# A change to a kernel

A Trainium2 kernel in raw Bass. Each change is traced through the code before it is run; then its result is given, and at the end why.

## The inputs

The reference program's inputs, by name, type and shape:

~~~text
x: float32 [16, 512, 128]
adj: float32 [512, 512]
L0_gnn_alpha_train: float32 [512]
L0_gnn_w: float32 [128, 128]
L0_gnn_d: float32 [128]
L0_gnn_fc_in_w: float32 [128, 128]
L0_gnn_fc_in_b: float32 [128]
L1_gnn_W1: float32 [128, 128]
L1_gnn_b1: float32 [128]
L1_gnn_W2: float32 [128, 128]
L1_gnn_b2: float32 [128]
~~~

## The kernel

This version passes the check below. Parts that the changes do not touch are left out, as marked.

~~~python
import numpy as np
import concourse.bass as bass
from concourse import mybir
from contextlib import ExitStack
F32 = mybir.dt.float32
ALU = mybir.AluOpType
ACT = mybir.ActivationFunctionType
AX = mybir.AxisListType
P = 128
N = 512
T = N // P
D = 128
B = 16
C = B * D
STEPS = 8
DT = 1.0 / STEPS
LEAF = 16
LEVELS = [32, 64, 128, 256, 512]
EPS = 2.0 ** -24
LN_EPS = 1e-5
TINY = 1e-34
BIG = 1024.0
CHUNKS = 24
SWEEPS = 4
SMALLEST = 1e-17
CHAIN = 4
UNROLL = 4
NEWTON = 9
INV = 7
# ... lines 30 to 54 left out
class Chain:
    def __init__(self, eng, sem):
        self.eng, self.sem, self.n = eng, sem, 0
    def __call__(self, ins):
        self.post(ins)
        self.sync()
    def post(self, ins):
        ins.then_inc(self.sem, 1)
        self.n += 1
    def sync(self):
        self.eng.wait_ge(self.sem, self.n)
    def restart(self):
        self.sync()
        self.eng.sem_clear(self.sem)
        self.n = 0
def take(eng, sem):
    eng.wait_ge(sem, 1)
    eng.sem_clear(sem)
def wide(ap, n):
    return ap.unsqueeze(2).broadcast_to([ap.shape[0], ap.shape[1], n])
def eig_gnn(nc, x, adj, alpha, w, d, fcw, fcb, W1, b1, W2, b2, consts, out, stop=99):
    ctx = ExitStack()
    with ctx:
        def sb(name, shape):
            return ctx.enter_context(nc.sbuf_tensor(name, shape, F32))
        def sem(name):
            return ctx.enter_context(nc.semaphore(name))
        ps = [ctx.enter_context(nc.psum_tensor(f"ps{i}", [P, N], F32)) for i in range(8)]
        ident = sb("ident", [P, P + 1])
        iota = sb("iota", [P, N])
        step = sb("step", [P, 2 * N])
# ... lines 86 to 91 left out
        before = sb("before", [P, T, N])
# ... lines 93 to 111 left out
        A = sb("A", [P, T, N])
        AsT = sb("AsT", [P, T, N])
        U = sb("U", [P, T, N])
        m1 = sb("m1", [P, T, N])
        m2 = sb("m2", [P, T, N])
        m3 = sb("m3", [P, T, N])
        drow = sb("drow", [P, N])
        erow = sb("erow", [P, N + 2])
        am = sb("am", [P, N + 8])
        qrow = sb("qrow", [P, N])
        small = sb("small", [P, 64])
        NL = N // LEAF
# ... lines 124 to 141 left out
        Vt = sb("Vt", [P, T, N])
        lam = sb("lam", [P, T])
        junk = sb("junk", [P, N])
        junk_a = sb("junk_a", [P, N])
# ... lines 146 to 161 left out
        s_col = sem("s_col")
        s_p = sem("s_p")
        s_row = sem("s_row")
        s_am = sem("s_am")
        s_xn = sem("s_xn")
        s_n2 = sem("s_n2")
        s_nrm = sem("s_nrm")
        s_au = sem("s_au")
        s_tv = sem("s_tv")
# ... lines 171 to 259 left out
        split = ctx.enter_context(nc.sbuf_tensor("split", [P, 4, 2 * T], BF16))
# ... lines 261 to 268 left out
        NPART = 3
        m1w = m1[:, :, :].rearrange("p t n -> p (t n)")
        lnv = sb("lnv", [P, 4, B])
        WG, WN, WNt, WX = (before[:, i, :].rearrange("p (a b) -> p a b", a=T) for i in range(T))
        WXt, WB, WBt, WS1 = (notafter[:, i, :].rearrange("p (a b) -> p a b", a=T) for i in range(T))
        WS2 = junk_a[:, :].rearrange("p (a b) -> p a b", a=T)
        WX1, WX2 = WG[:, :, :].rearrange("p a b -> p (a b)"), WN[:, :, :].rearrange("p a b -> p (a b)")
        feat = [m3[:, 0, :], m3[:, 1, :]]
        hid = [m3[:, 2, :], m3[:, 3, :]]
        def windows(b):
            wl = max(b, P)
            return [(w, wl, range(w // P, (w + wl) // P)) for w in range(0, N, wl)]
        def window(b, j):
            wl = max(b, P)
            w0 = j * P // wl * wl
            return slice(w0, w0 + wl)
        def while_leaves_left(eng, more, ready, sweep, after=None):
            left = eng.alloc_register("leaves_left")
            eng.wait_ge(ready, 1)
            eng.sem_clear(ready)
            with eng.Fori(0, CHUNKS):
                eng.reg_load(left, more[0:1, 0:1].bitcast(mybir.dt.int32))
                with eng.If_ne(left, 0):
                    with eng.Fori(0, SWEEPS):
                        sweep()
                    if after:
                        after()
                    take(eng, ready)
        am2 = Vt[:, :, :].rearrange("p t n -> p (t n)")[:, 0:N + 8]
        XN, AL, N2, NRM, NZ, SG, BETA, DLT, NDL, H2, R2, S, NKAP, NR2, INZ, RN = (small[:, i:i + 1] for i in range(16))
        QN = small[:, 24:25]
        ucol, ucol0, pcol, qc, qc2, uc2, acol, xcol, anext = (c4[:, i, :] for i in (0, 1, 2, 3, 4, 5, 6, 7, 8))
        @block.sync
        def _(sp):
            sp.dma_start(m1[:, :, :], adj.rearrange("(j p) n -> p j n", p=P)).then_inc(ld_adj, 16)
            n = 0
            for dst, name in ((ident[:, :], "c_ident"), (step[:, :], "c_step"), (iota[:, :], "c_iota"),
                              (leafsel[:, :], "c_leaf"), (base4[:, :, :], "c_base"), (own[:, :, :], "c_own"),
                              (sib[:, :, :], "c_sib"), (upper[:, :], "c_upper"), (lower[:, :], "c_lower"),
                              (eye[:, :, :], "c_eye"), (before[:, :, :], "c_before"), (notafter[:, :, :], "c_notafter")):
                src = consts[name]
                if len(dst.shape) == 3:
                    src = src.rearrange("p (a b) -> p a b", a=dst.shape[1])
                sp.dma_start(dst, src).then_inc(ld_c, 16)
            sp.dma_start(al4[:, :], alpha.rearrange("(j p) -> p j", p=P), allow_slow_non_contiguous=True).then_inc(ld_w, 16)
            for dst, src in ((dcol, d), (b1col, b1)):
                sp.dma_start(dst[:, :], src.rearrange("(p o) -> p o", o=1)).then_inc(ld_w, 16)
            for dst, src in ((fcb_r, fcb), (b2_r, b2)):
                sp.dma_start(dst[:, :], src.partition_broadcast(P)).then_inc(ld_w, 16)
            for dst, src in ((wmat, w), (fcw_s, fcw), (W1s, W1), (W2s, W2)):
                sp.dma_start(dst[:, :], src).then_inc(ld_w, 16)
            for j in range(T):
                sp.dma_start(xs[:, j, :].rearrange("p (b d) -> p b d", b=B),
                             x[:, j * P:(j + 1) * P, :].rearrange("b p d -> p b d")).then_inc(ld_x, 16)
            sp.wait_ge(s_adjfree, 2)
            sp.dma_start(m1[:, :, :], consts["c_below"].rearrange("p (a b) -> p a b", a=T)).then_inc(ld_t, 16)
            sp.dma_start(m2[:, :, :], consts["c_next"].rearrange("p (a b) -> p a b", a=T)).then_inc(ld_t, 16)
            if stop <= 2:
                sp.wait_ge(s_tri, 1)
                return
            sp.wait_ge(s_leaf, 1)
            sp.wait_ge(s_vz, 1)
            sp.wait_ge(s_zdone, 1)
            per = P // LEAF
            for b in range(NL):
                p0 = (b % per) * LEAF
                sp.dma_start(Vt[p0:p0 + LEAF, b // per, b * LEAF:(b + 1) * LEAF], Zq[b:b + 1, :, :]).then_inc(s_v, 16)
            for j in range(T):
                sp.dma_start(lam[:, j:j + 1], lamq[j * per:(j + 1) * per, :]).then_inc(s_v, 16)
            if stop <= 3:
                sp.wait_ge(s_v, 16 * (NL + T))
                return
            if stop <= 4:
                sp.wait_ge(s_vn, len(LEVELS))
                return
            for m in range(T):
                sp.wait_ge(s_y, m + 1)
                sp.dma_start(out[:, m * P:(m + 1) * P, :].rearrange("b p d -> p b d"),
                             xs[:, m, :].rearrange("p (b d) -> p b d", b=B)).then_inc(s_out, 16)
            sp.wait_ge(s_out, 16 * T)
        @block.tensor
        def _(pe):
# ... lines 351 to 358 left out
            for m in range(T):
# ... lines 360 to 362 left out
                last.then_inc(s_at, 1)
            def spread(bank, column, t=0):
                for j in range(t, T):
                    last = nc.tensor.transpose(bank[:, j * P:(j + 1) * P], column[:, j:j + 1].broadcast_to([P, P]),
                                               ident[:, 0:P])
                return last
            def spread_column(t):
                take(pe, s_col)
                spread(ps[0], acol, t).then_inc(s_row, 1)
            def spread_product(t):
                take(pe, s_p)
                spread(ps[1], pcol, t).then_inc(s_au, 1)
            pe.wait_ge(s_dg, 1)
            spread(ps[0], c4[:, 10, :]).then_inc(s_dr, 1)
# ... lines 377 to 417 left out
            pe.wait_ge(s_xe0, 2 * B)
            def euler(grp, piece):
                m, i = piece // 4, piece % 4
                if piece == 0:
# ... lines 422 to 449 left out
            def count_left():
                take(pe, s_left)
                nc.tensor.matmul(ps[0][0:1, 0:1], qs[:, 8:9], ones[0:NL, 0:1], start=True, stop=True).then_inc(s_leftp, 1)
# ... lines 453 to 596 left out
        def _(pool):
            if stop <= 2:
                return
            z = Chain(pool, s_z)
            ts, tt = nc.gpsimd.tensor_scalar, nc.gpsimd.tensor_tensor
            nc.gpsimd.memset(zt[:, :, :], 0.0).then_inc(s_rotd, 1)
            def sweep():
                take(pool, s_rot)
                for i in range(LEAF - 2, -1, -1):
                    sn, cs = rots[:, i, 0:1], rots[:, i, 1:2]
                    z.post(ts(zt[:, 0, :], Zq[:, i + 1, :], cs, None, ALU.mult))
                    z.post(ts(zt[:, 1, :], Zq[:, i, :], sn, None, ALU.mult))
                    z.post(ts(zt[:, 2, :], Zq[:, i, :], cs, None, ALU.mult))
                    z(ts(zt[:, 3, :], Zq[:, i + 1, :], sn, None, ALU.mult))
                    z.post(tt(Zq[:, i + 1, :], zt[:, 0, :], zt[:, 1, :], ALU.add))
                    z(tt(Zq[:, i, :], zt[:, 2, :], zt[:, 3, :], ALU.subtract))
                z.restart()
                nc.gpsimd.tensor_copy(zt[:, 0, 0:1], zt[:, 1, 0:1]).then_inc(s_rotd, 1)
            while_leaves_left(pool, more_g, s_moreg, sweep)
            nc.gpsimd.tensor_copy(zt[:, 2, 0:1], zt[:, 3, 0:1]).then_inc(s_zdone, 1)
        @block.scalar
        def _(act):
            def layernorm_scalar(done):
                for j in range(T):
                    act.wait_ge(s_lnc, done + j + 1)
                    nc.scalar.activation(m1w[:, :], hT[:, j * C:(j + 1) * C] if done else h[:, j, :],
                                         ACT.Square).then_inc(s_lnq, 1)
                    act.wait_ge(s_lnv, done + j + 1)
                    nc.scalar.activation(lnv[:, 1, :], lnv[:, 0, :], ACT.Sqrt).then_inc(s_lns, 1)
            act.wait_ge(s_dsq, 1)
            nc.scalar.activation(c4[:, 9, :], c4[:, 8, :], ACT.Sqrt).then_inc(s_sq, 1)
            def householder(t, odd):
                row_k = (am, am2)[odd]
                take(act, s_am)
                nc.scalar.activation(junk_a[:, t * P:N], row_k[:, t * P:N], ACT.Square, accum_out=XN).then_inc(s_xn, 1)
                take(act, s_n2)
                nc.scalar.activation(NRM, N2, ACT.Sqrt).then_inc(s_nrm, 1)
            act.wait_ge(ld_w, 16 * 9)
            nc.scalar.activation(c4[:, 13, :], al4[:, :], ACT.Exp, scale=-1.0).then_inc(s_exp, 1)
            act.wait_ge(s_ast, 1)
            for m in range(T):
                last = nc.scalar.activation(AsT[:, m, :], ps[1 + m][:, :], ACT.Copy)
            last.then_inc(s_at2, 1)
            for n in range(2 * B):
                b = n % B
                if n == 2 * B - 1:
                    nc.scalar.activation(junk_a[:, 0:1], ones[:, 0:1], ACT.Copy).then_inc(s_et, 1)
                act.wait_ge(s_xt0, n + 1)
                nc.scalar.activation(hT[:, b * N:(b + 1) * N], ps[2 + b % 4][:, :], ACT.Copy).then_inc(s_xe0, 1)
            def store_state(grp, piece):
                if piece % 4 == 3:
                    take(act, s_tb)
                    b = ((grp - 1) % 4) * 4 + piece // 4
                    nc.scalar.activation(hT[:, b * N:(b + 1) * N], ps[6 + (piece // 4) % 2][:, :],
                                         ACT.Copy).then_inc(s_et, 1)
                if piece == 15:
                    take(act, s_mb)
                    for m in range(T):
                        last = nc.scalar.activation(h[:, m, grp * N:(grp + 1) * N], ps[2 + m][:, :], ACT.Copy)
                    last.then_inc(s_eh, 1)
            for t in range(T):
                with act.Fori(0, 2):
                    for grp in range(4):
                        for piece in range(16):
                            householder(t, piece % 2)
                            store_state(grp, piece)
            layernorm_scalar(0)
            if stop <= 2:
                return
            def sweep():
                take(act, s_q1)
                nc.scalar.activation(qs[:, 1:2], qs[:, 0:1], ACT.Sqrt).then_inc(s_q1r, 1)
                for i in range(LEAF - 2, -1, -1):
                    take(act, s_qr)
                    nc.scalar.activation(qr[:, 1, i:i + 1], qr[:, 0, i:i + 1], ACT.Sqrt).then_inc(s_qrr, 1)
                    if i == LEAF - 8:
                        take(act, s_q2)
                        nc.scalar.activation(qs[:, 3:4], qs[:, 2:3], ACT.Sqrt).then_inc(s_q2r, 1)
            while_leaves_left(act, more_a, s_morea, sweep)
            if stop <= 3:
                return
            for li, b in enumerate(LEVELS):
                act.wait_ge(s_zzq, li + 1)
                nc.scalar.activation(rows[9][:, 1:N + 1], rows[4][:, 1:N + 1], ACT.Sqrt).then_inc(s_tau, 1)
                act.wait_ge(s_btp, li + 1)
                for i in range(T):
                    win = window(b, i)
                    last = nc.scalar.activation(m3[:, i, win], ps[i][:, win], ACT.Copy)
                last.then_inc(s_bt, 1)
                act.wait_ge(s_xq, li + 1)
# ... lines 687 to 693 left out
                for j in range(T):
                    win = window(b, j)
                    last = nc.scalar.activation(Vt[:, j, win], ps[j][:, win], ACT.Copy)
                last.then_inc(s_vn, 1)
            if stop <= 4:
# ... lines 699 to 719 left out
        def _(dve):
# ... lines 721 to 736 left out
            c(nc.vector.tensor_scalar(pos, deg, 0.0, None, ALU.is_gt))
            nc.vector.tensor_scalar(dmx, deg, TINY, None, ALU.max).then_inc(s_dsq, 1)
            dve.wait_ge(s_sq, 1)
            c(nc.vector.reciprocal(dis, dsq))
# ... lines 741 to 766 left out
            dve.wait_ge(s_as, 1)
            nc.vector.tensor_copy(junk[:, 0:1], ones[:, 0:1]).then_inc(s_adjfree, 2)
            dve.wait_ge(ld_w, 16 * 9)
            c(nc.vector.tensor_scalar(dcol[:, :], dcol[:, :], 0.0, 1.0, ALU.max, ALU.min))
            dve.wait_ge(s_wt, 1)
            c.post(nc.vector.tensor_copy(wT[:, :], ps[6][:, 0:P]))
# ... lines 773 to 786 left out
                                                 op0=ALU.mult, op1=ALU.add))
            for n in range(B):
                j, grp = n % T, n // T
                dve.wait_ge(s_h0, n + 1)
                nc.vector.tensor_tensor(h[:, j, grp * N:(grp + 1) * N].rearrange("p (b d) -> p b d", b=4),
                                        ps[2 + n % 4][:, :].rearrange("p (b d) -> p b d", b=4),
                                        fcb_r[:, :].unsqueeze(1).broadcast_to([P, 4, D]), ALU.add).then_inc(s_he0, 1)
            nc.vector.tensor_copy(junk[:, 0:1], ones[:, 0:1]).then_inc(s_eh, 1)
            dve.wait_ge(ld_t, 32)
            h_ = Chain(dve, s_tv)
            stt, ts, tt = nc.vector.scalar_tensor_tensor, nc.vector.tensor_scalar, nc.vector.tensor_tensor
            column = lambda tab, t, k: tab[:, t:T, bass.ds(k, 1)].rearrange("p j o -> p (j o)")
            def householder(t, kk, odd, last=False):
                c0 = P * t
                k = c0 + kk
                nk = k if last else k + 1
                u_row, u_before = ((am, am2), (am2, am))[odd]
                w = slice(c0, N)
                on = slice(t, T)
                def update_q(j):
                    h_.post(stt(out=A[:, j, w], in0=qrow[:, w], scalar=uc2[:, j:j + 1], in1=A[:, j, w],
                                op0=ALU.mult, op1=ALU.add))
                def update_u(j):
                    if j < T:
                        h_.post(stt(out=A[:, j, w], in0=u_before[:, w], scalar=qc2[:, j:j + 1], in1=A[:, j, w],
                                    op0=ALU.mult, op1=ALU.add))
                def product(j):
                    if j < T:
                        h_.post(stt(out=m3[:, j, w], in0=A[:, j, w], scalar=1.0, in1=u_row[:, w],
                                    op0=ALU.mult, op1=ALU.mult, accum_out=xcol[:, j:j + 1]))
                for j in range(t, T):
                    update_q(j)
                take(dve, s_row)
                tt(u_row[:, w], ps[0][:, w], step[:, bass.ds(N - 2 - kk, N - c0)], ALU.mult).then_inc(s_am, 1)
                h_.post(nc.vector.tensor_copy(drow[:, bass.ds(k, 1)], ps[0][:, bass.ds(k, 1)]))
                h_.post(nc.vector.tensor_copy(AL, ps[0][:, bass.ds(nk, 1)]))
                h_(tt(ucol0[:, on], acol[:, on], column(m1, t, k), ALU.mult))
                update_u(t)
                h_.post(ts(SG, AL, 0.0, -1.0, ALU.is_ge, ALU.mult))
                update_u(t + 1)
                take(dve, s_xn)
                h_(stt(out=H2, in0=AL, scalar=AL, in1=XN, op0=ALU.mult, op1=ALU.add))
                ts(N2, H2, TINY, None, ALU.max).then_inc(s_n2, 1)
                update_u(t + 2)
                update_u(t + 3)
                h_.post(ts(NZ, XN, 0.0, None, ALU.is_gt))
                h_(ts(INZ, XN, 0.0, None, ALU.is_equal))
                product(t)
                take(dve, s_nrm)
                h_(nc.vector.reciprocal(RN, NRM))
                product(t + 1)
                h_(stt(out=RN, in0=RN, scalar=N2, in1=NRM, op0=ALU.mult, op1=ALU.add))
                product(t + 2)
                h_(stt(out=BETA, in0=SG, scalar=0.5, in1=RN, op0=ALU.add, op1=ALU.mult))
                product(t + 3)
                h_(stt(out=DLT, in0=BETA, scalar=AL, in1=NZ, op0=ALU.subtract, op1=ALU.mult))
                h_(ts(NDL, DLT, -1.0, None, ALU.mult))
                stt(out=pcol[:, on], in0=column(A, t, nk), scalar=NDL, in1=xcol[:, on],
                    op0=ALU.mult, op1=ALU.add).then_inc(s_p, 1)
                h_.post(nc.vector.tensor_copy(u_row[:, bass.ds(k + 1, 1)], NDL))
                h_.post(stt(out=H2, in0=DLT, scalar=DLT, in1=XN, op0=ALU.mult, op1=ALU.add))
                h_.post(stt(out=ucol[:, on], in0=column(m2, t, k), scalar=NDL, in1=ucol0[:, on],
                            op0=ALU.mult, op1=ALU.add))
                h_(tt(erow[:, bass.ds(k, 1)], AL, DLT, ALU.add))
                h_.post(nc.vector.tensor_copy(column(U, t, k), ucol[:, on]))
                h_(tt(H2, H2, INZ, ALU.add))
                h_(nc.vector.reciprocal(R2, H2))
                h_(ts(NR2, R2, -2.0, None, ALU.mult))
                h_.post(ts(uc2[:, on], ucol[:, on], NR2, None, ALU.mult))
                take(dve, s_au)
                h_(stt(out=junk[:, w], in0=ps[1][:, w], scalar=1.0, in1=u_row[:, w],
                       op0=ALU.mult, op1=ALU.mult, accum_out=S))
                h_(ts(NKAP, S, R2, -1.0, ALU.mult, ALU.mult))
                h_.post(stt(out=qc[:, on], in0=ucol[:, on], scalar=NKAP, in1=pcol[:, on], op0=ALU.mult, op1=ALU.add))
                if last:
                    h_.restart()
                    return
                h_(stt(out=QN, in0=NDL, scalar=NKAP, in1=ps[1][:, bass.ds(k + 1, 1)], op0=ALU.mult, op1=ALU.add))
                h_.post(ts(qc2[:, on], qc[:, on], NR2, None, ALU.mult))
                h_(stt(out=anext[:, on], in0=uc2[:, on], scalar=QN, in1=column(A, t, k + 1), op0=ALU.mult, op1=ALU.add))
                stt(out=acol[:, on], in0=qc2[:, on], scalar=NDL, in1=anext[:, on],
                    op0=ALU.mult, op1=ALU.add).then_inc(s_col, 1)
                h_(stt(out=qrow[:, w], in0=u_row[:, w], scalar=NKAP, in1=ps[1][:, w], op0=ALU.mult, op1=ALU.add))
            for blank in (qrow[:, :], am2, uc2, qc2, acol):
                h_.post(nc.vector.memset(blank, 0.0))
            h_(nc.vector.tensor_copy(anext, column(A, 0, 0)))
            h_.restart()
            nc.vector.tensor_copy(acol, anext).then_inc(s_col, 1)
            for t in range(T):
                with dve.Fori(0, P if t < T - 1 else P - UNROLL, UNROLL) as kk:
                    for n in range(UNROLL):
                        householder(t, kk + n, n % 2)
                    h_.restart()
            for n in range(UNROLL):
                householder(T - 1, P - UNROLL + n, n % 2, n == UNROLL - 1)
            h_(nc.vector.memset(erow[:, N - 1:N + 2], 0.0))
            nc.vector.tensor_copy(junk[:, 0:1], ones[:, 0:1]).then_inc(s_tri, 1)
            if stop <= 2:
                return
            ln = Chain(dve, s_ln)
            per_batch = lambda ap: ap.rearrange("p (b d) -> p b d", b=B)
            def layernorm(j, done, a, b, centred, result):
                mean, var, sd = lnv[:, 2, :], lnv[:, 0, :], lnv[:, 1, :]
                if b is not None:
                    ln(nc.vector.tensor_tensor(centred, a, b, ALU.add))
                ln(nc.vector.tensor_reduce(mean, per_batch(centred), AX.X, ALU.add))
                ln(nc.vector.tensor_scalar(mean, mean, 1.0 / D, None, ALU.mult))
# ... lines 894 to 899 left out
                dve.wait_ge(s_lns, done + j + 1)
                ln(nc.vector.reciprocal(lnv[:, 3, :], sd))
                return nc.vector.tensor_tensor(per_batch(result), per_batch(centred), wide(lnv[:, 3, :], D), ALU.mult)
            dve.wait_ge(s_eh, 1)
            for j in range(T):
                ln(layernorm(j, 0, xs[:, j, :], h[:, j, :], h[:, j, :], xs[:, j, :]))
            q = Chain(dve, s_q)
            def magnitude(out, x):
                return nc.vector.scalar_tensor_tensor(out=out, in0=x, scalar=-1.0, in1=x, op0=ALU.mult, op1=ALU.max)
            U32 = mybir.dt.uint32
            R = NL
            nc.vector.memset(Vt[:, :, :], 0.0).then_inc(s_vz, 1)
            ae, dleaf, eleaf = m3[:, 0, :], m3[:, 1, :], m3[:, 2, :]
            q(magnitude(ae, erow[:, 0:N]))
            q.post(nc.vector.tensor_copy(dleaf, drow[:, :]))
            q(nc.vector.tensor_copy(eleaf, erow[:, 0:N]))
            q.post(nc.vector.memset(eleaf[:, LEAF - 1::LEAF], 0.0))
            q(nc.vector.tensor_tensor(dleaf[:, LEAF - 1:N - LEAF:LEAF], dleaf[:, LEAF - 1:N - LEAF:LEAF],
# ... lines 918 to 928 left out
            LEFT, REV, FWD, RF = S1(8), S1(9), S1(10), S1(11)
# ... lines 930 to 932 left out
            D_, E_ = Dq[:, 0:LEAF], Eq[:, 0:LEAF]
# ... lines 934 to 944 left out
            W_ = lambda i: qw[:, i, :]
# ... lines 946 to 948 left out
            V_ = lambda i: qr[:, i, 0:LEAF]
            at = lambda tab, i: qr[:, tab, i:i + 1]
            X, ROOT, RI, U_, NSG, MAG, TT, FF, PP, GT, BM, GG, EM, SE, INJ, ER = range(16)
# ... lines 952 to 965 left out
            def picked(acc, arr, onehot, scratch):
                q.post(stt(out=scratch, in0=arr, scalar=1.0, in1=onehot, op0=ALU.mult, op1=ALU.mult, accum_out=acc))
# ... lines 968 to 972 left out
            def two_by_two(n):
# ... lines 974 to 999 left out
                elif n == 6:
                    ts(S1(2), HN, TINY, None, ALU.max).then_inc(s_q2, 1)
                    q.post(tt(RZ, RZ, RT1, ALU.add))
                    q.post(ts(SC, CS, 0.0, 2.0, ALU.is_ge, ALU.mult))
# ... lines 1004 to 1038 left out
            def rotation(i):
# ... lines 1040 to 1056 left out
                SIN, COS = qraw[:, i, 0:1], qraw[:, i, 1:2]
# ... lines 1058 to 1070 left out
            def sweep():
# ... lines 1072 to 1097 left out
                q(tt(SG1, DIF, EL, ALU.mult))
                ts(S1(0), S1(0), TINY, None, ALU.max).then_inc(s_q1, 1)
                q.post(ts(SG1, SG1, 0.0, 2.0, ALU.is_ge, ALU.mult))
                q.post(ts(SG2, SG2, -1.0, None, ALU.add))
# ... lines 1102 to 1139 left out
            def count_left():
                nc.vector.tensor_copy(S1(62), S1(61)).then_inc(s_left, 1)
                take(dve, s_leftp)
                nc.vector.tensor_copy(more_a[:, :], ps[0][0:1, 0:1]).then_inc(s_morea, 1)
                nc.vector.tensor_copy(more_g[:, :], ps[0][0:1, 0:1]).then_inc(s_moreg, 1)
                nc.vector.tensor_copy(more_p[:, :], ps[0][0:1, 0:1]).then_inc(s_morep, 1)
                nc.vector.tensor_copy(more_d[:, :], ps[0][0:1, 0:1]).then_inc(s_mored, 1)
# ... lines 1147 to 1151 left out
            L = lambda i: lanes[:, i, :]
# ... lines 1153 to 1156 left out
            def own_value(dst, src):
                for j in range(T):
                    g.post(stt(out=junk[:, j * P:(j + 1) * P], in0=src[:, j * P:(j + 1) * P], scalar=1.0,
                               in1=ident[:, 0:P], op0=ALU.mult, op1=ALU.mult, accum_out=dst[:, j:j + 1]))
                g.sync()
            sg, ae2, u = qrow, am[:, 0:N], U_row
            ORG = small[:, 20:21]
            OWN, LOWOWN, OWNPEN = own_m[:, 0, :], own_m[:, 1, :], own_m[:, 2, :]
# ... lines 1165 to 1177 left out
            for li, b in enumerate(LEVELS):
# ... lines 1179 to 1192 left out
                g.sync()
                nc.vector.tensor_copy(small[:, 23:24], small[:, 22:23]).then_inc(s_z1, 1)
                dve.wait_ge(s_zr, li + 1)
                bl, bz, tol, tol2 = blk(0), blk(1), blk(2), blk(3)
# ... lines 1197 to 1240 left out
                g(ts(split[:, 3, 0:T], key4, BIG / 2, None, ALU.is_ge))
                nc.vector.tensor_copy(small[:, 23:24], small[:, 22:23]).then_inc(s_par, 1)
                dve.wait_ge(s_sr, li + 1)
                zs, ds, z2, zz, w, fl, cc, pv, tau = (row(i) for i in (0, 1, 2, 4, 5, 6, 7, 8, 9))
# ... lines 1245 to 1257 left out
                for n in range(CHAIN + 1):
# ... lines 1259 to 1276 left out
                    g(tt(fl, t1, pv, ALU.mult))
                nc.vector.tensor_copy(small[:, 23:24], small[:, 22:23]).then_inc(s_zzq, 1)
                dve.wait_ge(s_tau, li + 1)
                zsig, nss = row(5), row(8)
# ... lines 1281 to 1292 left out
                for r in range(T):
# ... lines 1294 to 1299 left out
                    g(tt(m2[:, r, most], m2[:, r, most], prod[:, most], ALU.subtract))
                nc.vector.tensor_copy(small[:, 23:24], small[:, 22:23]).then_inc(s_bm, 1)
                dall = row(12)
                g.post(tt(t1, after_of(7), after_of(7), ALU.mult))
# ... lines 1304 to 1309 left out
                g(tt(t1, t1, after_of(6), ALU.mult))
                g.post(tt(dall, t1, dp, ALU.add))
                g(tt(kp, kp, t2, ALU.mult))
                zf2, pen, dpen = row(2), row(3), row(4)
                g(tt(zsig, zsig, kp, ALU.mult))
                g.post(ts(pen, kp, -BIG, BIG, ALU.mult, ALU.add))
                if b < P:
                    tiles = lambda r: r.rearrange("p (q t) -> p q t", t=P)
                    over = lambda m: m.unsqueeze(1).broadcast_to([P, T, P])
                    g(tt(tiles(zsig), tiles(zsig), over(own[:, li, :]), ALU.mult))
                    g.post(tt(tiles(pen), tiles(pen), over(OWNPEN), ALU.add))
                g(tt(zf2, zsig, zsig, ALU.mult))
                g(tt(dpen, dall, pen, ALU.add))
                d4, act4, rho4, s24, nxt4 = (L(i) for i in range(9, 14))
                own_value(d4, dall)
                own_value(act4, kp)
                if b < P:
                    g(nc.vector.tensor_copy(each(t1), wide(rho, b)))
                    own_value(rho4, t1)
                else:
                    for j in range(T):
                        q_ = j * P // b
                        g.post(nc.vector.tensor_copy(rho4[:, j:j + 1], ae2[:, q_ * b + b // 2 - 1:q_ * b + b // 2]))
                for j in range(T):
                    win = window(b, j)
                    g.post(nc.vector.tensor_reduce(s24[:, j:j + 1], zf2[:, win], AX.X, ALU.add))
                    g(tt(m1[:, j, win], dpen[:, win], notafter[:, j, win], ALU.add))
                    g(nc.vector.tensor_reduce(nxt4[:, j:j + 1], m1[:, j, win], AX.X, ALU.min))
                last4, nlast, g4, h4, org4, t4, lo, hi, gR, gL = (L(i) for i in range(14, 24))
                F, Fp, a_, bb, H, Hp, neg, npos, q16, x1 = (L(i) for i in (24, 25, 26, 27, 28, 29, 30, 31, 32, 33))
                right, nright, nact, sum1, sum2 = (L(i) for i in range(34, 39))
                g(ts(last4, nxt4, BIG / 2, None, ALU.is_gt))
                g.post(ts(nlast, last4, -1.0, 1.0, ALU.mult, ALU.add))
                g(tt(g4, nxt4, d4, ALU.subtract))
                g.post(tt(x1, rho4, s24, ALU.mult))
                g(tt(g4, g4, nlast, ALU.mult))
                g.post(ts(nact, act4, -1.0, 1.0, ALU.mult, ALU.add))
                g(tt(x1, x1, last4, ALU.mult))
                g(tt(g4, g4, x1, ALU.add))
                g(tt(g4, g4, act4, ALU.mult))
                g(tt(g4, g4, nact, ALU.add))
                g(ts(h4, g4, 0.5, None, ALU.mult))
                wl = max(b, P)
                Dm = A[:, :, 0:wl]
                Rm = inv[:, :, 0:wl]
                def shifted(origin):
                    for j in range(T):
                        win = window(b, j)
                        g.post(stt(out=Dm[:, j, :], in0=dall[:, win], scalar=origin[:, j:j + 1], in1=pen[:, win],
                                   op0=ALU.subtract, op1=ALU.add))
                    g.sync()
                def secular(at, slope):
                    g(tt(Rm, Dm, wide(at, wl), ALU.subtract))
                    g(nc.vector.reciprocal(Rm, Rm))
                    for j in range(T):
                        g.post(stt(out=m2w[:, j, 0:wl], in0=Rm[:, j, :], scalar=1.0, in1=zf2[:, window(b, j)],
                                   op0=ALU.mult, op1=ALU.mult, accum_out=sum1[:, j:j + 1]))
                    g.sync()
                    if slope:
                        for j in range(T):
                            g.post(stt(out=m1[:, j, 0:wl], in0=Rm[:, j, :], scalar=1.0, in1=m2w[:, j, 0:wl],
                                       op0=ALU.mult, op1=ALU.mult, accum_out=sum2[:, j:j + 1]))
                        g.sync()
                        g.post(tt(Fp, sum2, rho4, ALU.mult))
                    g(tt(F, sum1, rho4, ALU.mult))
                    g(ts(F, F, 1.0, None, ALU.add))
                shifted(d4)
                secular(h4, False)
                g(ts(neg, F, 0.0, None, ALU.is_lt))
                g(tt(x1, nlast, act4, ALU.mult))
                g(tt(right, neg, x1, ALU.mult))
                g.post(ts(nright, right, -1.0, 1.0, ALU.mult, ALU.add))
                g(tt(neg, neg, right, ALU.subtract))
                g.post(tt(org4, right, nxt4, ALU.mult))
                g(tt(x1, nright, d4, ALU.mult))
                g.post(tt(org4, org4, x1, ALU.add))
                g(tt(neg, neg, right, ALU.subtract))
                g.post(tt(gR, right, g4, ALU.mult))
                g.post(tt(gL, nright, g4, ALU.mult))
                g(tt(lo, h4, neg, ALU.mult))
                g.post(tt(hi, lo, h4, ALU.add))
                g(stt(out=t4, in0=h4, scalar=0.5, in1=lo, op0=ALU.mult, op1=ALU.add))
                shifted(org4)
                for n in range(NEWTON):
                    secular(t4, True)
# ... lines 1395 to 1400 left out
                    g.post(tt(H, a_, bb, ALU.mult))
                    g(tt(x1, a_, nlast, ALU.mult))
                    g.post(tt(Fp, Fp, H, ALU.mult))
                    g(tt(x1, bb, x1, ALU.subtract))
                    g.post(tt(H, H, F, ALU.mult))
                    g(tt(x1, x1, F, ALU.mult))
                    g(tt(Hp, x1, Fp, ALU.add))
                    g.post(nc.vector.copy_predicated(lo, neg.bitcast(U32), t4))
                    g(nc.vector.reciprocal(Hp, Hp))
                    g.post(nc.vector.copy_predicated(hi, npos.bitcast(U32), t4))
                    g(tt(x1, H, Hp, ALU.mult))
                    g(tt(q16, hi, lo, ALU.subtract))
                    g.post(ts(q16, q16, 1.0 / 16, None, ALU.mult))
                    g(tt(x1, t4, x1, ALU.subtract))
                    g.post(tt(neg, q16, neg, ALU.mult))
                    g(tt(npos, q16, npos, ALU.mult))
                    g.post(tt(neg, hi, neg, ALU.subtract))
                    g(tt(npos, lo, npos, ALU.add))
                    g(tt(x1, x1, neg, ALU.min))
                    g(tt(t4, x1, npos, ALU.max))
                g(tt(x1, t4, act4, ALU.mult))
                g.post(tt(lam[:, :], org4, x1, ALU.add))
                g(stt(out=x1, in0=nact, scalar=BIG / 3, in1=x1, op0=ALU.mult, op1=ALU.add))
                g(tt(Rm, Dm, wide(x1, wl), ALU.subtract))
                g(nc.vector.reciprocal(Rm, Rm))
                for j in range(T):
                    win = window(b, j)
                    g(tt(m1[:, j, win], Rm[:, j, :], zsig[:, win], ALU.mult))
                    g.post(stt(out=m2w[:, j, 0:wl], in0=m1[:, j, win], scalar=1.0, in1=m1[:, j, win],
                               op0=ALU.mult, op1=ALU.mult, accum_out=sum1[:, j:j + 1]))
                g.sync()
                ts(L(29), sum1, TINY, None, ALU.max).then_inc(s_xq, 1)
                dve.wait_ge(s_xs, li + 1)
                g(nc.vector.reciprocal(sum2, L(30)))
                g(tt(sum2, sum2, act4, ALU.mult))
                for j in range(T):
                    win = window(b, j)
                    mine = slice(j * P, (j + 1) * P)
                    g(ts(m1[:, j, win], m1[:, j, win], sum2[:, j:j + 1], None, ALU.mult))
                    g(stt(out=m1[:, j, mine], in0=ident[:, 0:P], scalar=nact[:, j:j + 1], in1=m1[:, j, mine],
                          op0=ALU.mult, op1=ALU.add))
                nc.vector.tensor_copy(small[:, 23:24], small[:, 22:23]).then_inc(s_x, 1)
            if stop <= 4:
                return
            dve.wait_ge(s_vn, len(LEVELS))
            dve.wait_ge(s_wyp, 1)
# ... lines 1447 to 1449 left out
            for grp in range(T):
                g.post(stt(out=junk[:, grp * P:(grp + 1) * P], in0=ps[4][:, grp * P:(grp + 1) * P], scalar=1.0, in1=ident[:, 0:P],
                           op0=ALU.mult, op1=ALU.mult, accum_out=dg4[:, grp:grp + 1]))
            g.post(tt(WN, bank(4), four(upper[:, :]), ALU.mult))
            g(tt(WNt, bank(4), four(lower[:, :]), ALU.mult))
            g(ts(iv4, dg4, 0.0, None, ALU.is_equal))
            g(stt(out=iv4, in0=dg4, scalar=0.5, in1=iv4, op0=ALU.mult, op1=ALU.add))
            g(nc.vector.reciprocal(iv4, iv4))
            for grp in range(T):
                g.post(ts(WX[:, grp, :], ident[:, 0:P], iv4[:, grp:grp + 1], None, ALU.mult))
                g.post(ts(WXt[:, grp, :], ident[:, 0:P], iv4[:, grp:grp + 1], None, ALU.mult))
            g.restart()
            with dve.Fori(0, INV) as s:
# ... lines 1463 to 1471 left out
                g.restart()
            nc.vector.tensor_copy(small[:, 23:24], small[:, 22:23]).then_inc(s_wyi, 1)
            for n, grp in enumerate(reversed(range(T))):
                dve.wait_ge(s_q3, n + 1)
# ... lines 1476 to 1496 left out
_INS = ["x", "adj", "L0_gnn_alpha_train", "L0_gnn_w", "L0_gnn_d", "L0_gnn_fc_in_w", "L0_gnn_fc_in_b",
        "L1_gnn_W1", "L1_gnn_b1", "L1_gnn_W2", "L1_gnn_b2"]
STOP = 99
def kernel(**inputs):
# ... lines 1501 to 1504 left out
    for name in _INS:
        a = np.ascontiguousarray(inputs[name])
        arrays[f"in_{name}"] = a
        args.append(nc.dram_tensor(f"in_{name}", a.shape, mybir.dt.from_np(a.dtype), kind="ExternalInput").ap())
    for name, table in shape_constants().items():
        a = np.ascontiguousarray(table, dtype=np.float32)
        arrays[name] = a
        consts[name] = nc.dram_tensor(name, a.shape, F32, kind="ExternalInput").ap()
    out = nc.dram_tensor("out_0", (B, N, D), F32, kind="ExternalOutput").ap()
# ... lines 1514 to 1517 left out
~~~

## The check

Each version is built for the chip and then run in the instruction-level simulator with its race detector on. The run must end, and the outputs must be finite and agree with the reference within bounds. A version can fail by a data race, a semaphore race, a deadlock, NaN or inf, wrong values, a read of memory that it has not written, or a refusal by the build. The simulator fills memory that was never written with NaN and refuses most reads of bytes that still belong to an earlier tile.

## Change 1, to the kernel above

~~~diff
--- before.py
+++ after.py
@@ -294,9 +294,8 @@
                     if after:
                         after()
                     take(eng, ready)
-        am2 = Vt[:, :, :].rearrange("p t n -> p (t n)")[:, 0:N + 8]
         XN, AL, N2, NRM, NZ, SG, BETA, DLT, NDL, H2, R2, S, NKAP, NR2, INZ, RN = (small[:, i:i + 1] for i in range(16))
-        QN = small[:, 24:25]
+        KAP, AL2, XNI = (small[:, i:i + 1] for i in (24, 25, 26))
         ucol, ucol0, pcol, qc, qc2, uc2, acol, xcol, anext = (c4[:, i, :] for i in (0, 1, 2, 3, 4, 5, 6, 7, 8))
         @block.sync
         def _(sp):
@@ -625,10 +624,9 @@
                     nc.scalar.activation(lnv[:, 1, :], lnv[:, 0, :], ACT.Sqrt).then_inc(s_lns, 1)
             act.wait_ge(s_dsq, 1)
             nc.scalar.activation(c4[:, 9, :], c4[:, 8, :], ACT.Sqrt).then_inc(s_sq, 1)
-            def householder(t, odd):
-                row_k = (am, am2)[odd]
+            def householder(t):
                 take(act, s_am)
-                nc.scalar.activation(junk_a[:, t * P:N], row_k[:, t * P:N], ACT.Square, accum_out=XN).then_inc(s_xn, 1)
+                nc.scalar.activation(junk_a[:, t * P:N], am[:, t * P:N], ACT.Square, accum_out=XN).then_inc(s_xn, 1)
                 take(act, s_n2)
                 nc.scalar.activation(NRM, N2, ACT.Sqrt).then_inc(s_nrm, 1)
             act.wait_ge(ld_w, 16 * 9)
@@ -658,7 +656,7 @@
                 with act.Fori(0, 2):
                     for grp in range(4):
                         for piece in range(16):
-                            householder(t, piece % 2)
+                            householder(t)
                             store_state(grp, piece)
             layernorm_scalar(0)
             if stop <= 2:
@@ -796,89 +794,89 @@
             h_ = Chain(dve, s_tv)
             stt, ts, tt = nc.vector.scalar_tensor_tensor, nc.vector.tensor_scalar, nc.vector.tensor_tensor
             column = lambda tab, t, k: tab[:, t:T, bass.ds(k, 1)].rearrange("p j o -> p (j o)")
-            def householder(t, kk, odd, last=False):
-                c0 = P * t
-                k = c0 + kk
+            def householder(w0, kk, last=False):
+                t = w0 // P
+                k = w0 + kk
                 nk = k if last else k + 1
-                u_row, u_before = ((am, am2), (am2, am))[odd]
-                w = slice(c0, N)
+                w = slice(w0, N)
                 on = slice(t, T)
-                def update_q(j):
-                    h_.post(stt(out=A[:, j, w], in0=qrow[:, w], scalar=uc2[:, j:j + 1], in1=A[:, j, w],
-                                op0=ALU.mult, op1=ALU.add))
-                def update_u(j):
-                    if j < T:
-                        h_.post(stt(out=A[:, j, w], in0=u_before[:, w], scalar=qc2[:, j:j + 1], in1=A[:, j, w],
-                                    op0=ALU.mult, op1=ALU.add))
                 def product(j):
                     if j < T:
-                        h_.post(stt(out=m3[:, j, w], in0=A[:, j, w], scalar=1.0, in1=u_row[:, w],
+                        h_.post(stt(out=m3[:, j, w], in0=A[:, j, w], scalar=1.0, in1=am[:, w],
                                     op0=ALU.mult, op1=ALU.mult, accum_out=xcol[:, j:j + 1]))
-                for j in range(t, T):
-                    update_q(j)
+                def update_p(j):
+                    if j < T:
+                        h_.post(stt(out=A[:, j, w], in0=ps[1][:, w], scalar=uc2[:, j:j + 1], in1=A[:, j, w],
+                                    op0=ALU.mult, op1=ALU.add))
                 take(dve, s_row)
-                tt(u_row[:, w], ps[0][:, w], step[:, bass.ds(N - 2 - kk, N - c0)], ALU.mult).then_inc(s_am, 1)
-                h_.post(nc.vector.tensor_copy(drow[:, bass.ds(k, 1)], ps[0][:, bass.ds(k, 1)]))
+                h_.post(tt(am[:, w], ps[0][:, w], step[:, bass.ds(N - 2 - kk, N - w0)], ALU.mult))
                 h_.post(nc.vector.tensor_copy(AL, ps[0][:, bass.ds(nk, 1)]))
-                h_(tt(ucol0[:, on], acol[:, on], column(m1, t, k), ALU.mult))
-                update_u(t)
-                h_.post(ts(SG, AL, 0.0, -1.0, ALU.is_ge, ALU.mult))
-                update_u(t + 1)
+                h_(nc.vector.tensor_copy(drow[:, bass.ds(k, 1)], ps[0][:, bass.ds(k, 1)]))
+                tt(ucol0[:, on], acol[:, on], column(m1, t, k), ALU.mult).then_inc(s_am, 1)
+                h_.post(ts(AL2, AL, AL, TINY, ALU.mult, ALU.max))
+                h_.post(ts(SG, AL, 0.0, 0.5, ALU.is_ge, ALU.subtract))
+                product(t)
+                product(t + 1)
                 take(dve, s_xn)
-                h_(stt(out=H2, in0=AL, scalar=AL, in1=XN, op0=ALU.mult, op1=ALU.add))
-                ts(N2, H2, TINY, None, ALU.max).then_inc(s_n2, 1)
-                update_u(t + 2)
-                update_u(t + 3)
+                h_.sync()
+                tt(N2, AL2, XN, ALU.add).then_inc(s_n2, 1)
+                product(t + 2)
                 h_.post(ts(NZ, XN, 0.0, None, ALU.is_gt))
-                h_(ts(INZ, XN, 0.0, None, ALU.is_equal))
-                product(t)
+                h_(stt(out=XNI, in0=XN, scalar=0.0, in1=XN, op0=ALU.is_equal, op1=ALU.add))
                 take(dve, s_nrm)
-                h_(nc.vector.reciprocal(RN, NRM))
-                product(t + 1)
+                h_.post(nc.vector.reciprocal(RN, NRM))
+                product(t + 3)
+                h_.sync()
                 h_(stt(out=RN, in0=RN, scalar=N2, in1=NRM, op0=ALU.mult, op1=ALU.add))
-                product(t + 2)
-                h_(stt(out=BETA, in0=SG, scalar=0.5, in1=RN, op0=ALU.add, op1=ALU.mult))
-                product(t + 3)
-                h_(stt(out=DLT, in0=BETA, scalar=AL, in1=NZ, op0=ALU.subtract, op1=ALU.mult))
-                h_(ts(NDL, DLT, -1.0, None, ALU.mult))
+                h_(tt(BETA, SG, RN, ALU.mult))
+                h_(stt(out=NDL, in0=BETA, scalar=AL, in1=NZ, op0=ALU.add, op1=ALU.mult))
                 stt(out=pcol[:, on], in0=column(A, t, nk), scalar=NDL, in1=xcol[:, on],
                     op0=ALU.mult, op1=ALU.add).then_inc(s_p, 1)
-                h_.post(nc.vector.tensor_copy(u_row[:, bass.ds(k + 1, 1)], NDL))
-                h_.post(stt(out=H2, in0=DLT, scalar=DLT, in1=XN, op0=ALU.mult, op1=ALU.add))
-                h_.post(stt(out=ucol[:, on], in0=column(m2, t, k), scalar=NDL, in1=ucol0[:, on],
-                            op0=ALU.mult, op1=ALU.add))
-                h_(tt(erow[:, bass.ds(k, 1)], AL, DLT, ALU.add))
-                h_.post(nc.vector.tensor_copy(column(U, t, k), ucol[:, on]))
-                h_(tt(H2, H2, INZ, ALU.add))
-                h_(nc.vector.reciprocal(R2, H2))
+                h_.post(stt(out=H2, in0=NDL, scalar=NDL, in1=XNI, op0=ALU.mult, op1=ALU.add))
+                h_.post(nc.vector.tensor_copy(am[:, bass.ds(k + 1, 1)], NDL))
+                h_(stt(out=ucol[:, on], in0=column(m2, t, k), scalar=NDL, in1=ucol0[:, on],
+                       op0=ALU.mult, op1=ALU.add))
+                h_.post(nc.vector.reciprocal(R2, H2))
+                h_.post(tt(erow[:, bass.ds(k, 1)], AL, NDL, ALU.subtract))
+                h_(nc.vector.tensor_copy(column(U, t, k), ucol[:, on]))
                 h_(ts(NR2, R2, -2.0, None, ALU.mult))
                 h_.post(ts(uc2[:, on], ucol[:, on], NR2, None, ALU.mult))
                 take(dve, s_au)
-                h_(stt(out=junk[:, w], in0=ps[1][:, w], scalar=1.0, in1=u_row[:, w],
+                if last:
+                    h_.sync()
+                    return
+                h_(stt(out=junk[:, w], in0=ps[1][:, w], scalar=1.0, in1=am[:, w],
                        op0=ALU.mult, op1=ALU.mult, accum_out=S))
-                h_(ts(NKAP, S, R2, -1.0, ALU.mult, ALU.mult))
-                h_.post(stt(out=qc[:, on], in0=ucol[:, on], scalar=NKAP, in1=pcol[:, on], op0=ALU.mult, op1=ALU.add))
-                if last:
-                    h_.restart()
-                    return
-                h_(stt(out=QN, in0=NDL, scalar=NKAP, in1=ps[1][:, bass.ds(k + 1, 1)], op0=ALU.mult, op1=ALU.add))
+                h_.post(tt(KAP, S, NR2, ALU.mult))
+                update_p(t)
+                h_.sync()
+                h_.post(stt(out=qc[:, on], in0=ucol[:, on], scalar=KAP, in1=pcol[:, on], op0=ALU.mult, op1=ALU.add))
+                update_p(t + 1)
+                h_.sync()
                 h_.post(ts(qc2[:, on], qc[:, on], NR2, None, ALU.mult))
-                h_(stt(out=anext[:, on], in0=uc2[:, on], scalar=QN, in1=column(A, t, k + 1), op0=ALU.mult, op1=ALU.add))
-                stt(out=acol[:, on], in0=qc2[:, on], scalar=NDL, in1=anext[:, on],
+                update_p(t + 2)
+                update_p(t + 3)
+                h_.sync()
+                stt(out=acol[:, on], in0=qc2[:, on], scalar=NDL, in1=column(A, t, k + 1),
                     op0=ALU.mult, op1=ALU.add).then_inc(s_col, 1)
-                h_(stt(out=qrow[:, w], in0=u_row[:, w], scalar=NKAP, in1=ps[1][:, w], op0=ALU.mult, op1=ALU.add))
-            for blank in (qrow[:, :], am2, uc2, qc2, acol):
-                h_.post(nc.vector.memset(blank, 0.0))
+                for j in range(t, T):
+                    h_.post(stt(out=A[:, j, w], in0=am[:, w], scalar=qc2[:, j:j + 1], in1=A[:, j, w],
+                                op0=ALU.mult, op1=ALU.add))
+                h_.sync()
             h_(nc.vector.tensor_copy(anext, column(A, 0, 0)))
             h_.restart()
             nc.vector.tensor_copy(acol, anext).then_inc(s_col, 1)
-            for t in range(T):
-                with dve.Fori(0, P if t < T - 1 else P - UNROLL, UNROLL) as kk:
+            for w0 in range(0, N, P // 2):
+                if w0 % P:
+                    h_(nc.vector.memset(am[:, w0 - P // 2:w0], 0.0))
+                    h_.restart()
+                final = w0 == N - P // 2
+                with dve.Fori(0, P // 2 - (UNROLL if final else 0), UNROLL) as kk:
                     for n in range(UNROLL):
-                        householder(t, kk + n, n % 2)
+                        householder(w0, kk + n)
                     h_.restart()
             for n in range(UNROLL):
-                householder(T - 1, P - UNROLL + n, n % 2, n == UNROLL - 1)
+                householder(w0, P // 2 - UNROLL + n, n == UNROLL - 1)
             h_(nc.vector.memset(erow[:, N - 1:N + 2], 0.0))
             nc.vector.tensor_copy(junk[:, 0:1], ones[:, 0:1]).then_inc(s_tri, 1)
             if stop <= 2:
~~~

### Trace

1. Hunks in order.
- H1: removes the alias `am2` of `Vt` and `QN`; adds `KAP, AL2, XNI` = `small` columns 24, 25, 26.
- H2: ScalarE `householder(t)` always squares `am[:, t*P:N]` into `XN`; `s_am`, `s_xn`, `s_n2`, `s_nrm` unchanged.
- H3: the call loses `piece % 2`.
- H4: DVE `householder(w0, kk)`: window `w = w0:N`, single row `am`; `s_am` moves to the `ucol0` instruction; new scalar algebra; `A` is updated in the same step from `ps[1]` and `am`; the `blank` memsets go; eight half-tile loops with a memset of `am[:, w0-64:w0]`.

2. Counts. DVE: 7×64 + 60 + 4 = 512 steps; ScalarE: 4×2×4×16 = 512. `t = w0 // P` changes at k = 128, 256, 384, as before, so the PE's `spread_column(t)` and `spread_product(t)` still match. `s_row`, `s_xn`, `s_nrm`, `s_au` are each taken once per step; the `last` return comes after `take(dve, s_au)`. `s_col` is raised once before the loops and on 511 steps. No count is short. The PE lines that call the spreads (422 to 449, `euler`) are left out.

3. Chain `s_tv` inside `Fori`. Each trip enters after a `h_.restart()` (the prologue, the memset's restart, or the previous loop's last trip) and ends with one, so `n` starts at 0 in every trip. The four tail steps count on from 0, and the final `h_(memset(erow...))` continues that count. Every post is waited for before a clear, because `restart` syncs first.

4. Indices. The `step` slice starts at `N-2-kk` with length `N-w0`; column c = w0+i reads `step[N-2-k+c]`, the same formula as before. Worst end: w0=0, kk=0: 510+512 = 1022 ≤ 1024; w0=448, kk=63: start 447. `am[:, k+1]` at k=511 is column 512 < 520. `column(A, t, k+1)` sits after the `last` return; `nk = k` there.

5. Does `s_am` still cover `am`? The write `h_.post(tt(am[:, w], ...))` is followed by `h_(tensor_copy(drow...))`, which waits for all three posts; only then the `ucol0` instruction raises `s_am`. ScalarE's read is ordered after the write. `AL` is likewise complete before `AL2` and `SG` read it. Write-after-read: ScalarE's Square raises `s_xn`, taken by DVE before `am[:, k+1]` is patched and before the next step's write.

6. ScalarE reads `am[:, t*P:N]`, wider than `w` when w0 = 64, 192, 320, 448. The memset of `am[:, w0-64:w0]` zeroes exactly `t*P:w0`; it is waited for by `h_`, and follows `take(dve, s_xn)` of step w0−1. It is needed: step k=62 patches column 63. At w0=128 ScalarE reads 128:512, all rewritten. At k=0 `w` is the whole row 0:512, written first. No unwritten read here.

7. `ucol0` is written by an instruction that raises `s_am`, not `s_tv`. Its reader `ucol` comes after `take(dve, s_xn)`, reached through `s_am` → ScalarE → `s_xn`. Ordered. The same path orders its read of `acol` before the new `acol` write. `N2` (raises `s_n2`) is read by the `RN` instruction after `take(dve, s_nrm)`. `AL2` is synced by `h_.sync()` before `tt(N2, AL2, XN)`. `pcol` (raises `s_p`) is read by `qc` after `take(dve, s_au)`. `XN` is last read by `XNI`, synced, long before the next `s_am`. `NRM` is last read by the synced `RN` line.

8. `xcol`. `product(t)`, `(t+1)` are synced after `s_xn`, `(t+2)` by `h_(XNI)`, `(t+3)` by the sync after the reciprocal. All precede `pcol`. The patch of `am[:, k+1]` follows those syncs, so products see the unpatched row, and `h_(ucol)` completes the patch before `S` reads it.

9. `acol` against `A`. `acol` reads `column(A, t, k+1)` and raises `s_col` only; the next instruction writes `A[:, t, w]`, which includes column k+1, with no wait. This is a write after a read on one engine. The Trainium skill, "PSUM — Partial Sum Buffer", gives the VectorE queue as strict FIFO; "VectorE: DVE Perf Modes" warns about same-engine read-after-write only. A later streaming instruction writes behind the earlier one's 4-element read. The printed passing code has this shape: `acol` read `anext`-like scratch, and `pcol` reads `NDL`, but closer is old `tt(ucol0, acol...)`, which was synced, so it gives no precedent. Old `product(t+3)` was posted and old `update_q(j)`/`update_u(j)` both wrote `A[:, j, w]`; those had `h_(tt(ucol0...))` between them, and old `anext` read `A` under a synced `h_`. The passing code thus synced this read before the write; the new code does not. Whether the detector orders a same-engine write after a read, the Trainium skill does not say. This stays open. Evidence from unchanged lines: `g.post(tt(dall, t1, dp, ALU.add))` then `g(tt(kp, kp, t2, ...))` touch different bytes, but `g.post(tt(neg, q16, neg))`... and `g.post(copy_predicated(lo, neg, t4))` are synced later; `g.post(tt(org4, org4, x1, ALU.add))` is followed by `neg`. In old `householder`, `h_(ts(NDL, DLT...))` gives none either. No unsynced case is printed.

10. Read-after-write on `A`. `update_p(t)`, `(t+1)` are each synced, `(t+2)`, `(t+3)` and `qc2` by the sync before `acol`. The trailing updates end in `h_.sync()`, before the next products. `KAP` and `qc` are synced before use; `uc2` by `h_(S)`.

11. PSUM. `ps[0]` is read only in the three synced instructions; the PE rewrites it after `s_col`. `ps[1]` is read by `S` and `update_p`, all synced before `s_col`; the PE rewrites it after the next `s_p`. Each instruction has one PSUM input, as before.

12. Removed memsets. `uc2`, `qc2` are now written in step 0 before their reads; `acol` by the prologue copy; `Vt` is zeroed later by `memset(Vt...)`. `qrow` is now never written in this phase, and later `sg = qrow`; its first use is in left-out lines. `ORG` is column 20, clear of 24 to 26.

13. Values. `SG` = ±0.5 with the sign of `AL`, `RN` ≈ 2·norm, `BETA` = sign·norm, `NDL` = (`AL`+`BETA`)·`NZ`, equal to old −`DLT`; `erow` = `AL`−`NDL` matches; `H2` = `NDL`²+`XN`+(`XN`==0) matches. With r = 1/`H2`: needed A −2r(u pᵀ + p uᵀ) + 4r²S u uᵀ. `update_p` adds −2r u pᵀ; `qc` = p −2rS u; `qc2`·uᵀ adds −2r p uᵀ + 4r²S u uᵀ. Correct. `acol` = updated column + `qc2`·u[k+1] with u[k+1] = `NDL`. Columns below w0 go stale, where u is zero; `pcol` entries for rows below w0 come from updated columns ≥ w0 and stay finite.

14. Weighing. Counts, indices, initial writes and algebra close. The one unsynchronised pair is step 9: the `acol` read of column k+1 of `A` and the following write of `A[:, t, w]`, met at k=0 on every schedule; no semaphore joins them. The passing code guarded every such pair with a wait, including the `g.sync()` patterns for scratch reuse, which suggests that the detector counts it. Against that, the queue is in order and only read-after-write is documented as unsafe. The forecast leans on the in-order queue closing a write behind a read; the riskiest access remains this one, with a data race as the alternative.

Verdict before the run: it passes the check (chance of passing: 62 in 100).

### Result

The version failed with a data race.

~~~text
RaceCondition: Single-core race (core 0)
WRITE(A) without proper synchronization with prior op READ(A) which is DVE instruction #108, but this WRITE is only synchronized with DVE instructions through #107.
Prior Instruction I-7129 : DVE TensorScalarPtr wait:S[s_tv]>=31 out=[dt.float32@c4_set+24:[[64, 128], [1, 4]]] in=[dt.float32@c4_set+16:[[64, 128], [1, 4]], dt.float32@small_set+8:[[64, 128], [1, 1]], dt.float32@A_set:R[DVE_tmp_7094][[2048, 128], [512, 4]]] op0=AluOpType.mult reverse0=False op1=AluOpType.add reverse1=False apply_transpose=False is_tensor_scalar_addr=False is_scalar_tensor_tensor=True is_tensor_tensor_scan=False negate_second_output=False  update:S[s_col]++1
Current Instruction I-7130 : DVE TensorScalarPtr out=[dt.float32@A_set:[[2048, 128], [1, 512]]] in=[dt.float32@am_set:[[520, 128], [1, 512]], dt.float32@c4_set+16:[[64, 128], [1, 1]], dt.float32@A_set:[[2048, 128], [1, 512]]] op0=AluOpType.mult reverse0=False op1=AluOpType.add reverse1=False apply_transpose=False is_tensor_scalar_addr=False is_scalar_tensor_tensor=True is_tensor_tensor_scan=False negate_second_output=False  update:S[s_tv]++1
~~~

## Trying a fix

Step 9 found this pair: I-7129 is the `acol` read of `column(A, t, k + 1)`, DVE #108, raising only `s_col`; I-7130 writes `A`, ordered through #107. A repair can count that read on `s_tv` before the write; copying the column to `anext` does so.

~~~diff
--- before.py
+++ after.py
@@ -858,5 +858,6 @@
                 update_p(t + 3)
                 h_.sync()
-                stt(out=acol[:, on], in0=qc2[:, on], scalar=NDL, in1=column(A, t, k + 1),
+                h_(nc.vector.tensor_copy(anext[:, on], column(A, t, k + 1)))
+                stt(out=acol[:, on], in0=qc2[:, on], scalar=NDL, in1=anext[:, on],
                     op0=ALU.mult, op1=ALU.add).then_inc(s_col, 1)
                 for j in range(t, T):
~~~

The copy is waited for on `s_tv`, so no read of `A` is pending when the trailing updates write it. `acol` then reads only `c4` and `NDL`; their next writes follow `take(dve, s_row)`, reached through `s_col` and the PE. The extra post is waited for before each `restart`. The remaining risk is a second unguarded pair or a numerical bound that the race hid; the other printed pairs close, so a pass is likely. Chance of passing: 85 in 100.

The patched version produced NaN or inf.

~~~text
NonfiniteError: h has 1 nonfinite elements, 0.00152587890625%
~~~

### A second try, on top of the first

The race is gone; a fault behind it shows. One nonfinite value at 0.00152587890625% means 65536 elements, 128 by 512. That is the size of `Rm[:, j, :]` for `wl` 512; `inv` is likely a view of `h`. A bad row value would repeat on all partitions, and a zero gap would hit two poles. One element suggests a deflated lane: `g4` is set to 1 by `nact`, so `secular` probes 0.5 and smaller points beside `d4`, where another active pole can lie exactly, and `reciprocal` meets zero. The change's new rounding of `drow` and `erow` likely moved a pole there. A repair must keep deflated lanes off all poles in every probe, leaving active lanes' values alone. Shifting the origin by `BIG / 3` does; the final `x1` must then drop its own offset.

~~~diff
--- before.py
+++ after.py
@@ -1373,5 +1373,6 @@
                     g(tt(F, sum1, rho4, ALU.mult))
                     g(ts(F, F, 1.0, None, ALU.add))
-                shifted(d4)
+                g(stt(out=x1, in0=nact, scalar=-BIG / 3, in1=d4, op0=ALU.mult, op1=ALU.add))
+                shifted(x1)
                 secular(h4, False)
                 g(ts(neg, F, 0.0, None, ALU.is_lt))
@@ -1389,5 +1390,6 @@
                 g.post(tt(hi, lo, h4, ALU.add))
                 g(stt(out=t4, in0=h4, scalar=0.5, in1=lo, op0=ALU.mult, op1=ALU.add))
-                shifted(org4)
+                g(stt(out=x1, in0=nact, scalar=-BIG / 3, in1=org4, op0=ALU.mult, op1=ALU.add))
+                shifted(x1)
                 for n in range(NEWTON):
                     secular(t4, True)
@@ -1420,5 +1422,4 @@
                 g(tt(x1, t4, act4, ALU.mult))
                 g.post(tt(lam[:, :], org4, x1, ALU.add))
-                g(stt(out=x1, in0=nact, scalar=BIG / 3, in1=x1, op0=ALU.mult, op1=ALU.add))
                 g(tt(Rm, Dm, wide(x1, wl), ALU.subtract))
                 g(nc.vector.reciprocal(Rm, Rm))
~~~

Active lanes keep their numbers, since `nact` is 0 there. Deflated lanes see `Dm` near `BIG / 3` or above, with probes of at most 1, so no divisor is zero; `lam` still uses `org4`, and `sum2` still zeroes their vectors. `x1` is free at both places and every use is waited for. The risk is the diagnosis: the link from `h` to `inv` and lines 1395 to 1400 are not printed, and the nonfinite element may arise elsewhere. Chance of passing: 50 in 100.

The patched version passed the check.

The first run shows the race gone once the copy is waited for, at the price of one more waited instruction before `acol`. The second run passes, so the nonfinite value is gone, but the deflated-lane account rests on left-out lines and its three hunks were not tested apart; no chip run was made. "0.5 and smaller points" is too narrow: with `F` below zero, `t4` starts at 0.75.

## Why change 1 failed

The race is decided by a rule that the message itself supplies: VectorE queue order does not count as ordering a write of `A` after a read of it; a wait on a count that the read raised does. Before the change, `h_(stt(out=anext[:, on], ...))` supplied that wait.

The second fault has its own rule: `reciprocal` needs a nonzero divisor in every lane, also in one whose result is later multiplied by zero. For a deflated lane `g4` becomes 1, so `h4` is 0.5, and nothing printed keeps another active pole from lying at `d4` + 0.5 or at `org4` plus a later `t4`. That this lane gave the nonfinite value is likely, not shown: the link from `h` to `inv` is left out.

The Trainium skill, "VectorE: DVE Perf Modes", measures stale data for a same-engine read-after-write; whether the write after the read does harm on a chip is unclear.

The trace in hindsight. Step 9 named the right pair; step 14 dismissed it: "The forecast leans on the in-order queue closing a write behind a read". The support was step 9's "A later streaming instruction writes behind the earlier one's 4-element read", which took queue order for completion order without a source. The same page says that a held instruction starts only when every earlier Vector instruction has finished, and that one that is not held starts earlier.

Two statements about waits were false: "No unsynced case is printed" (step 9) and "guarded every such pair" (step 14). The passing kernel has `g.post(tt(lam[:, :], org4, x1, ALU.add))` directly before a write of `x1`, so the first try's "the other printed pairs close" was false too. The definition of `g` is left out, so why that pair raises nothing is not settled; the patched version no longer has that write. The counts and indices of steps 2 and 4 recount correctly. Step 6's reason for the memset, "It is needed: step k=62 patches column 63", does not hold: step k = 63 still has `w0` = 0 and rewrites `am` columns 0 to 511 before the memset. This has no part in either failure.

The nonfinite value was not foreseen. Step 13 compared the algebra exactly and did not follow new rounding in `drow` and `erow` into the later `reciprocal` calls.

To carry over. When a raw Bass change makes a VectorE instruction that signals only another engine's semaphore read a buffer that a later VectorE instruction overwrites, look for a wait between the two; if the earlier version waited on that read and the new one does not, treat it as a data race rather than trusting queue order.
